# A change to a kernel

A Trainium2 kernel in raw Bass. Each change is traced through the code before it is run; then its result is given, and at the end why.

## The inputs

From the reference program:

~~~python
kernel_name = 'mk_seq_postln_d2_jaxref_r8_896d1f'
~~~

The reference program's inputs, by name, type and shape:

~~~text
L0_attn_x: float32 [32, 256, 128]
L0_attn_w_qkv: float32 [128, 384]
L0_attn_b_qkv: float32 [384]
L0_attn_a_q: float32 [8, 16]
L0_attn_b_q: float32 [16, 8]
L0_attn_a_v: float32 [8, 16]
L0_attn_b_v: float32 [16, 8]
L0_attn_w_proj: float32 [128, 128]
L0_attn_b_proj: float32 [128]
L0_ffn_gate_w: float32 [8, 128]
L0_ffn_w1: float32 [8, 128, 128]
L0_ffn_b1: float32 [8, 128]
L0_ffn_w2: float32 [8, 128, 128]
L0_ffn_b2: float32 [8, 128]
L1_attn_w_qkv: float32 [128, 384]
L1_attn_w_proj: float32 [128, 128]
L1_ffn_signatures_raw: float32 [64, 128]
L1_ffn_knot_values: float32 [8]
L1_ffn_temperature: float32 [1]
L1_ffn_compress_w1: float32 [128, 32]
L1_ffn_compress_b1: float32 [32]
L1_ffn_compress_w2: float32 [32, 2]
L1_ffn_compress_b2: float32 [2]
L1_ffn_spline_w1: float32 [64, 2, 16]
L1_ffn_spline_b1: float32 [64, 16]
L1_ffn_spline_w2: float32 [64, 16, 1]
L1_ffn_spline_b2: float32 [64, 1]
L1_ffn_directions: float32 [64, 128]
L1_ffn_norm_gamma: float32 [128]
L1_ffn_norm_beta: float32 [128]
L1_ffn_output_scale: float32 [1]
~~~

## The kernel

This version passes the check below. Parts that the changes do not touch are left out, as marked.

~~~python
from contextlib import ExitStack
import concourse.bass as bass
import numpy as np
from concourse import mybir
F32 = mybir.dt.float32
BF16 = mybir.dt.bfloat16
I32 = mybir.dt.int32
ALU = mybir.AluOpType
ACT = mybir.ActivationFunctionType
AX_X = mybir.AxisListType.X
P = 128
B, N, C = 32, 256, 128
H, D = 16, 8
# ... lines 14 to 19 left out
PARTS = 3
KROWS = PARTS * PARTS * D
MROWS = 2
# ... lines 23 to 25 left out
SLOTS = 3
# ... lines 27 to 36 left out
DEPTH = 5
# ... lines 38 to 43 left out
    def has(self, lag):
        return self.loop or 0 <= self.off - lag < self.total
    def seq(self, lag, k=1, c=0):
        return self.i * (self.slots * k) + (k * (self.off - lag) + c)
    def slot(self, lag):
        return (self.off - lag) % self.slots
    def turn(self, lag, k=16, c=0):
        return self.i * k + (k * ((self.off - lag) // self.slots + 1) + c)
def apart(eng, mem):
    eng.sem_inc(mem["apart"], 1)
def wait(eng, sem, value):
    if not isinstance(value, int) or value > 0:
        eng.wait_ge(sem, value)
def pipeline(eng, step, slots=SLOTS, depth=DEPTH, total=B, ahead=1):
    first = depth
    loops = (total - ahead - first) // slots
    for s in range(first):
        step(Step(0, s, slots, total))
    with eng.Fori(0, loops) as i:
        for r in range(slots):
            step(Step(i, first + r, slots, total))
    for s in range(first + slots * loops, total + depth - 1):
        step(Step(0, s, slots, total))
def attention(nc, name, mem, causal, x_dram, lora, rope):
    at = AT[name]
    x_all, wqk, wv, wo, bqk, bv, bo = (mem[k] for k in ("x_all", "wqk", "wv", "wo", "bqk", "bv", "bo"))
    ident, ident_h, mask_qk, mask_kq = (mem[k] for k in ("ident", "ident_h", "mask_qk", "mask_kq"))
# ... lines 71 to 73 left out
    with ExitStack() as ctx:
        def sb(label, shape, dt=F32):
            return ctx.enter_context(nc.sbuf_tensor(f"{name}_{label}", shape, dt))
        def sem(label):
            return nc.alloc_semaphore(name=f"{name}_{label}")
        scratch = nc.dram_tensor(f"{name}_scratch", (SLOTS, K_BLOCK + 2 * PARTS - 1, P, N), BF16, kind="Internal").ap()
        x_in, q_st, k_st, v_sb = (mem[k] for k in ("x_in", "q_st", "k_st", "v_sb"))
        xT = sb("xT", [P, SLOTS, N])
# ... lines 82 to 113 left out
        xT_ready, qk_ready, v_ready, rows_ready, mT_ready, cols_ready, pv_ready, o_ready, onT_ready, y_ready = (
            sem(x) for x in ("xT_ready", "qk_ready", "v_ready", "rows_ready", "mT_ready", "cols_ready", "pv_ready",
                             "o_ready", "onT_ready", "y_ready"))
        xT_kept, qk_kept, v_kept, max_kept, mhi_kept, mparts_kept, mT_kept, probs_kept, oT_kept = (
            sem(x) for x in ("xT_kept", "qk_kept", "v_kept", "max_kept", "mhi_kept", "mparts_kept", "mT_kept",
# ... lines 119 to 135 left out
        def _(sp):
            def load_x(st, lag):
                wait(sp, xT_ready, st.seq(lag, c=1 - SLOTS))
# ... lines 139 to 141 left out
            def step(st):
# ... lines 143 to 148 left out
                if st.has(1):
# ... lines 150 to 152 left out
                    wait(sp, cols_ready, st.seq(SLOTS + 1, H, H))
                    for j in range(PARTS):
                        rows = slice(PARTS * D * j, PARTS * D * (j + 1))
# ... lines 156 to 159 left out
                if st.has(2) and x_dram is not None:
                    sp.dma_start(x_all[:, bass.ds(st.seq(2, TB), TB), :],
                                 x_dram[:, bass.ds(st.seq(2, TB), TB), :]).then_inc(x_old_loaded[st.slot(2)], 16)
# ... lines 163 to 166 left out
                if st.has(0):
# ... lines 168 to 170 left out
                    wait(sp, q_stacked[sl], st.turn(SLOTS, 16 * STACKS))
                    apart(sp, mem)
                    wait(sp, k_stacked[sl], st.turn(SLOTS, 16 * STACKS))
# ... lines 174 to 181 left out
        def _(pool):
            def step(st):
                if st.has(4) and x_dram is not None:
                    wait(pool, y_kept, st.seq(4))
# ... lines 186 to 235 left out
        def _(act):
            def step(st):
                for n in range(H):
                    if st.has(3):
                        u, j = n // 4, n % 4
                        act.wait_ge(cols_ready, st.seq(3, H, n + 1))
                        if j == 0:
                            wait(act, pv_ready, st.seq(3, 4, u + 1 - PROBS))
                        nc.scalar.activation(probs_of(st, 3, u)[:, j, 0:W], col_ps[:, n % 2, 0:W], ACT.Exp,
                                             scale=scale).then_inc(probs_kept, 1)
                    if n == at["act_xT"] and st.has(0):
                        act.wait_ge(xT_ready, st.seq(0, c=1))
                        wait(act, v_ready, st.seq(SLOTS, c=1))
                        nc.scalar.copy(xT[:, st.slot(0), :], in_ps[:, 0:N]).then_inc(xT_kept, 1)
# ... lines 250 to 255 left out
                    for s in range(2):
                        if n == at["act_qk"][s] and st.has(0):
                            if s == 0:
                                act.wait_ge(qk_ready, st.seq(0, c=1))
                                wait(act, rest_kept, st.seq(0))
# ... lines 261 to 264 left out
                            if lora:
                                nc.scalar.activation(qk[:, s, :], in_ps[:, s * N:(s + 1) * N], ACT.Identity,
                                                     bias=bqk[:, s:s + 1]).then_inc(qk_kept, 1)
                            else:
                                nc.scalar.copy(qk[:, s, :], in_ps[:, s * N:(s + 1) * N]).then_inc(qk_kept, 1)
                    for g in range(2):
                        if n == at["act_oT"][g] and st.has(4):
                            act.wait_ge(pv_ready, st.seq(4, 4, 4))
                            wait(act, o_ready, st.seq(4))
                            nc.scalar.copy(oT_sb[:, g * N:(g + 1) * N], out_ps[:, g * N:(g + 1) * N])\
                                .then_inc(oT_kept, 1)
                    if n == at["act_onT"] and st.has(4):
                        act.wait_ge(onT_ready, st.seq(4, c=1))
                        wait(act, y_ready, st.seq(4))
                        nc.scalar.copy(onT_sb[:, :], fin_ps[:, 0:N]).then_inc(onT_kept, 1)
# ... lines 280 to 287 left out
        def _(dve):
            def row_max(st, u):
                p, t = u // TB, u % TB
                if u % NH == 0:
                    wait(dve, mparts_kept, st.seq(2, 2, u // NH - 1))
# ... lines 293 to 298 left out
            def split_max(st, g):
                dve.wait_ge(max_kept, st.seq(2, UNITS, UNITS // 2 * (g + 1)))
                wait(dve, mT_ready, st.seq(3, 2, g + 1))
# ... lines 302 to 306 left out
            def keep_v(st):
                dve.wait_ge(v_ready, st.seq(2, c=1))
                wait(dve, pv_ready, st.seq(2 + SLOTS, 4, 4))
# ... lines 310 to 317 left out
            def normalise_o(st):
                dve.wait_ge(o_ready, st.seq(4, c=1))
                wait(dve, onT_ready, st.seq(4))
# ... lines 321 to 329 left out
            def add_residual(st):
# ... lines 331 to 336 left out
                if name in LN_ON_POOL:
                    wait(dve, ln_kept, st.seq(4, TB))
# ... lines 339 to 376 left out
        def _(pe):
            def transpose_x(st):
# ... lines 379 to 385 left out
                last.then_inc(xT_ready, 1)
# ... lines 387 to 399 left out
            def project_qk(st):
                pe.wait_ge(xT_kept, st.seq(0, c=1))
# ... lines 402 to 436 left out
            def score_rows(st, u):
# ... lines 438 to 442 left out
                wait(pe, max_kept, st.seq(2, UNITS, u + 1 - ROW_BANKS))
# ... lines 444 to 455 left out
            def score_cols(st, n):
# ... lines 457 to 461 left out
                wait(pe, probs_kept, st.seq(3, H, n - 1))
                bank = col_ps[:, n % 2, :]
                rows = KROWS + MROWS
# ... lines 465 to 474 left out
            def sum_values(st, lag, u):
                g, a = u // 2, u % 2
                if u == 0:
                    wait(pe, oT_kept, st.seq(lag, 2))
                    pe.wait_ge(v_kept, st.seq(lag, TB, TB))
                pe.wait_ge(probs_kept, st.seq(lag, H, 4 * u + 4))
                for t in range(TB):
                    first = t * P if causal else 0
                    for j in range(4):
                        h = head(4 * u + j)
                        last = nc.tensor.matmul(out_ps[32 * j:32 * j + 32, g * N + first:(g + 1) * N],
# ... lines 486 to 488 left out
                                                skip_group_check=True)
# ... lines 490 to 521 left out
GT = 8
# ... lines 523 to 527 left out
def moe(nc, mem, w):
    x_all, x_mid, ident = mem["x_all"], mem["x_mid"], mem["ident"]
    with ExitStack() as ctx:
        def sb(label, shape, dt=F32):
            return ctx.enter_context(nc.sbuf_tensor(f"moe_{label}", shape, dt))
        def sem(label):
            return nc.alloc_semaphore(name=f"moe_{label}")
# ... lines 535 to 539 left out
        xT = sb("xT", [P, 2, GT * P])
# ... lines 541 to 574 left out
        xT_ready, xT_kept, gates_ready, gates_kept, logits_ready, logits_kept = (
            sem(x) for x in ("xT_ready", "xT_kept", "gates_ready", "gates_kept", "logits_ready", "logits_kept"))
# ... lines 577 to 583 left out
        exT_ready, exT_kept, h_ready, pre_kept, h_kept, hT_ready, hT_kept, y_ready = (
            sem(x) for x in ("exT_ready", "exT_kept", "h_ready", "pre_kept", "h_kept", "hT_ready", "hT_kept",
# ... lines 586 to 588 left out
        def measure(dve, st, group, counted):
            tiles, j = bass.ds(group * GT, GT), st.slot(0)
# ... lines 591 to 598 left out
            nc.vector.tensor_copy(mean[:, tiles], mv[:, j, :, 0]).then_inc(mean_kept, 1)
            nc.vector.tensor_scalar(var[:, tiles], mv[:, j, :, 1], EPS, None, ALU.add).then_inc(var_kept, 1)
        with nc.Block() as block:
            @block.sync
            def _(sp):
                def step(st):
                    if st.has(0):
                        j = st.slot(0)
                        wait(sp, xT_ready, st.seq(1))
# ... lines 608 to 611 left out
            def _(pool):
# ... lines 613 to 617 left out
                def step(st):
                    if st.has(0):
                        pool.wait_ge(var_kept, st.seq(0, c=1))
                        tiles = bass.ds(st.seq(0, GT), GT)
# ... lines 622 to 630 left out
            def _(pe):
                def step(st):
                    if st.has(0):
                        j = st.slot(0)
                        pe.wait_ge(xs_loaded[j], st.turn(0))
                        wait(pe, xT_kept, st.seq(1, 2))
# ... lines 637 to 639 left out
                        last.then_inc(xT_ready, 1)
                    if st.has(1):
# ... lines 642 to 644 left out
                        pe.wait_ge(xT_kept, st.seq(1, 2, 2))
                        wait(pe, gates_kept, st.seq(2))
                        for g in range(4):
                            last = nc.tensor.matmul(g_ps[32 * g:32 * g + 32, j, 0:2 * P], gate_T[:, :],
                                                    xT[:, j, 2 * g * P:(2 * g + 2) * P], start=True, stop=True,
                                                    skip_group_check=True)
                        last.then_inc(gates_ready, 1)
                    if st.has(2):
                        j = st.slot(2)
                        pe.wait_ge(gates_kept, st.seq(2, c=1))
                        wait(pe, logits_kept, st.seq(3))
# ... lines 656 to 664 left out
            def _(act):
# ... lines 666 to 668 left out
                def step(st):
                    if st.has(0):
                        j = st.slot(0)
                        act.wait_ge(xT_ready, st.seq(0, c=1))
                        wait(act, gates_ready, st.seq(1))
                        for b in range(2):
                            nc.scalar.copy(xT[:, j, b * 512:(b + 1) * 512], t_ps[:, j, b, :]).then_inc(xT_kept, 1)
                    if st.has(1):
                        j = st.slot(1)
                        act.wait_ge(gates_ready, st.seq(1, c=1))
                        wait(act, logits_ready, st.seq(2))
                        nc.scalar.copy(gates_sb[:, j, :], g_ps[:, j, 0:2 * P]).then_inc(gates_kept, 1)
# ... lines 681 to 684 left out
                with act.Fori(0, LN_SPLIT) as i:
                    for t in range(GT):
                        tile = bass.ds(i * GT + t, 1)
                        nc.scalar.activation(x_mid[:, tile, :].rearrange("p t c -> p (t c)"),
                                             x_all[:, tile, :].rearrange("p t c -> p (t c)"), ACT.Identity,
                                             bias=shift[:, tile], scale=rstd[:, tile]).then_inc(ln_kept, 1)
            @block.vector
            def _(dve):
# ... lines 693 to 744 left out
                with dve.Fori(LN_SPLIT, GROUPS) as i:
                    for t in range(GT):
                        tile = bass.ds(i * GT + t, 1)
# ... lines 748 to 752 left out
        with nc.Block() as block:
            @block.sync
            def _(sp):
                with sp.If(sp.value_load(flag[0:1, 0:1], min_val=0, max_val=1) > 0):
                    for n, k in enumerate(("1", "2")):
# ... lines 758 to 760 left out
                        sp.dma_start(e_b[:, n, :, :].rearrange("p e c -> p (e c)"),
                                     bass.AP(b.tensor, b.offset, [[0, P], [1, E * C]])).then_inc(e_loaded, 16)
                    with sp.Fori(0, TILES // MT) as g:
                        sp.wait_ge(experts_done, g + FREE)
                        sp.dma_start(e_x[:, :, :], x_all[:, bass.ds(g * MT, MT), :]).then_inc(e_x_loaded, 16)
# ... lines 766 to 769 left out
            def _(pe):
                with pe.If(pe.value_load(flag[0:1, 0:1], min_val=0, max_val=1) > 0):
                    for s in (h_ready, hT_ready, y_ready):
                        pe.sem_inc(s, FREE)
                    pe.wait_ge(e_loaded, 64)
                    for n in range(2):
                        for half in range(2):
# ... lines 777 to 779 left out
                            for q in range(E // 2):
                                last = nc.tensor.transpose(t_ps[:, 0, k % 2, q * P:(q + 1) * P],
                                                           e_w[:, n, half * E // 2 + q, :], ident[:, :])
                            last.then_inc(ewT_ready, 1)
                    pe.wait_ge(ewT_kept, 4)
                    with pe.Fori(0, TILES // MT) as g:
                        pe.wait_ge(e_x_loaded, g * 16 + 16)
                        pe.wait_ge(exT_kept, g + FREE)
                        for t in range(MT):
                            last = nc.tensor.transpose(t_ps[:, 0, 0, t * P:(t + 1) * P], e_x[:, t, :], ident[:, :])
                        last.then_inc(exT_ready, 1)
                        pe.wait_ge(exT_kept, g + (1 + FREE))
                        apart(pe, mem)
                        with pe.Fori(0, E) as e:
                            pe.wait_ge(pre_kept, g * E + e + FREE)
                            for t in range(MT):
                                last = nc.tensor.matmul(t_ps[:, 0, 1, t * P:(t + 1) * P], e_xT[:, t * P:(t + 1) * P],
                                                        e_wT[:, 0, bass.ds(e, 1), :].rearrange("p e c -> p (e c)"),
                                                        start=True, stop=True)
                            last.then_inc(h_ready, 1)
                            pe.wait_ge(h_kept, g * E + (e + (1 + FREE)))
                            pe.wait_ge(hT_kept, g * E + e + FREE)
                            for t in range(MT):
                                last = nc.tensor.transpose(t_ps[:, 1, 0, t * P:(t + 1) * P], e_h[:, t, :],
                                                           ident[:, :])
# ... lines 805 to 807 left out
                            for t in range(MT):
                                last = nc.tensor.matmul(t_ps[:, 1, 1, t * P:(t + 1) * P], e_hT[:, t * P:(t + 1) * P],
                                                        e_wT[:, 1, bass.ds(e, 1), :].rearrange("p e c -> p (e c)"),
# ... lines 811 to 825 left out
            def _(act):
                with act.If(act.value_load(flag[0:1, 0:1], min_val=0, max_val=1) > 0):
                    for s in (exT_kept, h_kept, hT_kept):
                        act.sem_inc(s, FREE)
                    for k in range(4):
                        act.wait_ge(ewT_ready, k + 1)
                        nc.scalar.copy(e_wT[:, k // 2, k % 2 * 4:k % 2 * 4 + 4, :].rearrange("p e c -> p (e c)"),
                                       t_ps[:, 0, k % 2, :]).then_inc(ewT_kept, 1)
                    with act.Fori(0, TILES // MT) as g:
                        act.wait_ge(exT_ready, g + 1)
                        act.wait_ge(h_ready, g * E + FREE)
                        nc.scalar.copy(e_xT[:, :], t_ps[:, 0, 0, :]).then_inc(exT_kept, 1)
                        with act.Fori(0, E) as e:
                            act.wait_ge(pre_kept, g * E + (e + (1 + FREE)))
                            act.wait_ge(hT_ready, g * E + e + FREE)
                            nc.scalar.activation(e_h[:, :, :], e_pre[:, :, :], ACT.Silu).then_inc(h_kept, 1)
                            act.wait_ge(hT_ready, g * E + (e + (1 + FREE)))
                            act.wait_ge(y_ready, g * E + e + FREE)
                            nc.scalar.copy(e_hT[:, :], t_ps[:, 1, 0, :]).then_inc(hT_kept, 1)
# ... lines 845 to 848 left out
            def _(dve):
                with dve.If(dve.value_load(flag[0:1, 0:1], min_val=0, max_val=1) > 0):
# ... lines 851 to 860 left out
                    with dve.Fori(0, TILES // MT) as g:
# ... lines 862 to 864 left out
                        apart(dve, mem)
                        with dve.Fori(0, E) as e:
                            dve.wait_ge(h_ready, g * E + (e + (1 + FREE)))
                            dve.wait_ge(h_kept, g * E + e + FREE)
                            nc.vector.tensor_tensor(
                                e_pre[:, :, :], t_ps[:, 0, 1, :].rearrange("p (t c) -> p t c", c=C),
                                e_b[:, 0, bass.ds(e, 1), :].broadcast_to([P, MT, C]), ALU.add).then_inc(pre_kept, 1)
                            dve.wait_ge(y_ready, g * E + (e + (1 + FREE)))
                            nc.vector.tensor_tensor(
                                e_y[:, :, :], t_ps[:, 1, 1, :].rearrange("p (t c) -> p t c", c=C),
                                e_b[:, 1, bass.ds(e, 1), :].broadcast_to([P, MT, C]), ALU.add).then_inc(y_kept, 1)
                            dve.wait_ge(y_kept, g * E + (e + (1 + FREE)))
                            for t in range(MT):
                                nc.vector.scalar_tensor_tensor(
                                    out=e_acc[:, t, :], in0=e_y[:, t, :],
                                    scalar=weight[:, bass.ds(g * MT + t, 1), bass.ds(e, 1)].rearrange(
# ... lines 881 to 884 left out
                        nc.vector.tensor_tensor(x_all[:, bass.ds(g * MT, MT), :], x_all[:, bass.ds(g * MT, MT), :],
# ... lines 886 to 891 left out
                    with dve.Fori(0, TILES) as t:
                        tile = bass.ds(t, 1)
# ... lines 894 to 900 left out
NT = 64
TPC = 8
NC = NT // TPC
COMP = 32
GRID = 16
KNOTS = 8
W1, B1, W2, B2, DIR = 0, 2 * GRID, 3 * GRID, 4 * GRID, 4 * GRID + 1
TABLE = DIR + C
NS = NC + NT
AT_H = P - COMP
SG = 4
# ... lines 912 to 918 stand in the diff
    sigs, cb1, cw2, table = (mem[k] for k in ("sigs", "cb1", "cw2", "table"))
# ... lines 920 to 932 stand in the diff
                       (W2, w["L1_ffn_spline_w2"].rearrange("t g one -> t (g one)")),
                       (B2, w["L1_ffn_spline_b2"]), (DIR, w["L1_ffn_directions"])):
            eng.dma_start(table[rows, at:at + of.shape[1]], of).then_inc(mem["ffn_loaded"], 16)
def spline_tables(nc, dve, mem, tmp, chain):
    above, below, sums, table_rest = tmp
    rawT, knots, rises, temp, sigs, table, table_hm, table_l, out_scale = (
        mem[k] for k in ("rawT", "knots", "rises", "temp", "sigs", "table", "table_hm", "table_l", "out_scale"))
# ... lines 940 to 944 left out
    dve.wait_ge(mem["ffn_loaded"], 16 * SPLINE_LOADS)
# ... lines 946 to 949 left out
    then(nc.vector.tensor_tensor(sigs[:, NC:NS], rawT[:, :], above[:, :], ALU.add))
    by_tile = sigs[:, NC:NS].rearrange("p (c t) -> p t c", t=TPC)
# ... lines 952 to 956 left out
    then(nc.vector.tensor_tensor(sigs[:, 0:NC], above[:, 0:NC], below[:, 0:NC], ALU.subtract))
# ... lines 958 to 968 left out
def spline_ffn(nc, mem, w, out_tiles):
    x_all, ident, ident_h = mem["x_mid"], mem["ident"], mem["ident_h"]
    knots, rises, temp, sigs, cb1, cw2, cb2, table_hm, table_l, gamma, beta = (
        mem[k] for k in ("knots", "rises", "temp", "sigs", "cb1", "cw2", "cb2", "table_hm", "table_l", "gamma",
                         "beta"))
    x_beta = mem["x_all"]
    with ExitStack() as ctx:
        def sb(label, shape, dt=F32):
            return ctx.enter_context(nc.sbuf_tensor(f"ffn_{label}", shape, dt))
        def sem(label):
            return nc.alloc_semaphore(name=f"ffn_{label}")
# ... lines 980 to 988 stand in the diff
        onehot = sb("onehot", [P, TILES, 2, NT], BF16)
        value, pos, low, val, rise, equal, score, cluster, local = (
            sb(x, [P, TILES, TPC]) for x in ("value", "pos", "low", "val", "rise", "equal", "score", "cluster",
                                            "local"))
        top = sb("top", [P, TILES])
        equals = [equal] + [sb(f"equal{n}", [P, TILES, TPC]) for n in (1, 2)]
        ohT = sb("ohT", [P, SPLINE_SLOTS, RG * P], BF16)
        rows = sb("rows", [P, SPLINE_SLOTS, RG, TABLE])
        bent = sb("bent", [P, 2, RG, GRID])
        mag = sb("mag", [P, RG])
        y = sb("y", [P, SPLINE_SLOTS, RG, C])
        z = sb("z", [P, SPLINE_SLOTS, RG, C])
        stats = sb("stats", [P, 2, RG, 6])
        mv = sb("mv", [P, 2, RG, 2])
        var = sb("var", [P, 2, RG])
        rstd = sb("rstd", [P, SPLINE_SLOTS, 2, RG])
# ... lines 1005 to 1025 stand in the diff
                    if st.has(0):
                        j = st.slot(0)
                        wait(sp, xT_ready, st.seq(1))
                        sp.dma_start(xs[:, j, :, :], x_all[:, bass.ds(st.seq(0, SG), SG), :])\
                            .then_inc(xs_loaded[j], 16)
                scored(sp, step)
            @block.gpsimd
            def _(pool):
# ... lines 1034 to 1038 left out
                with pool.Fori(0, TILES // RG) as i:
                    tiles = bass.ds(i * RG, RG)
                    nc.gpsimd.tensor_tensor(x_beta[:, tiles, :], x_all[:, tiles, :],
# ... lines 1042 to 1044 left out
            def _(pe):
                def step(st):
                    if st.has(0):
                        j = st.slot(0)
                        pe.wait_ge(xs_loaded[j], st.turn(0))
                        wait(pe, xT_kept, st.seq(1))
                        for t in range(SG):
                            last = nc.tensor.transpose(t_ps[:, j, t * P:(t + 1) * P], xs[:, j, t, :], ident[:, :])
                        last.then_inc(xT_ready, 1)
                    if st.has(1):
# ... lines 1055 to 1083 stand in the diff
                def step(st):
# ... lines 1085 to 1103 stand in the diff
                for k in range(2):
                    act.wait_ge(pos_ready, k + 1)
                    nc.scalar.activation(pos[:, :, :], value[:, :, :], ACT.Exp).then_inc(exp_kept, 1)
            @block.vector
            def _(dve):
                done = [0]
                def issue(ins):
                    ins.then_inc(chain, 1)
                    done[0] += 1
                    return done[0]
                def then(ins):
# ... lines 1115 to 1134 stand in the diff
                    return ap.unsqueeze(2).broadcast_to([P, TILES, TPC])
                def calibrate(of, k):
                    nc.vector.tensor_scalar(value[:, :, :], of, temp[:, :], 88.0, ALU.mult, ALU.min)\
                        .then_inc(pos_ready, 1)
                    dve.wait_ge(exp_kept, k + 1)
                    then(nc.vector.tensor_scalar(pos[:, :, :], pos[:, :, :], 1.0, None, ALU.add))
# ... lines 1141 to 1179 left out
                then(nc.vector.tensor_tensor(big[:, :, :].rearrange("p n (c t) -> p n c t", c=NC),
                                             scores[:, :, NC:NS].rearrange("p n (c t) -> p n c t", c=NC),
# ... lines 1182 to 1200 left out
        def steps(eng, step):
            pipeline(eng, step, SPLINE_SLOTS, SPLINE_DEPTH, BENT_GROUPS, 0)
        with nc.psum_tensor("ffn_o_ps", [P, SPLINE_SLOTS, 512], F32) as o_ps, \
                nc.psum_tensor("ffn_r_ps", [P, RG // 2, 512], F32) as r_ps, nc.Block() as block:
            @block.sync
            def _(sp):
                def step(st):
                    if st.has(5):
                        sp.wait_ge(o_kept, st.seq(5, RG, RG))
                        tiles = bass.ds(st.seq(5, RG), RG)
                        sp.dma_start(out_tiles[:, tiles, :], x_all[:, tiles, :]).then_inc(stored, 16)
# ... lines 1212 to 1214 left out
            def _(pe):
                def step(st):
                    if st.has(0):
                        b = st.slot(0)
                        wait(pe, ohT_kept, st.seq(SPLINE_SLOTS, c=1))
                        for t in range(RG):
                            last = nc.tensor.transpose(
                                o_ps[:, b, t * P // 2:(t + 1) * P // 2].bitcast(BF16),
                                onehot[:, bass.ds(st.seq(0, RG, t), 1), :, :].rearrange("p n k t -> p (n k t)"),
# ... lines 1224 to 1226 left out
                        wait(pe, rows_kept, st.seq(0, RG // 2))
                        for t in range(RG):
                            to = r_ps[:, t // 2, t % 2 * TABLE:(t % 2 + 1) * TABLE]
                            one = ohT[:, st.slot(0), t * P:(t + 1) * P]
                            nc.tensor.matmul(to, one, table_hm[:, :], start=True, stop=False)
                            last = nc.tensor.matmul(to, one, table_l[:, :], start=False, stop=True)
# ... lines 1233 to 1235 left out
            def _(act):
                def step(st):
                    if st.has(0):
                        sl = st.slot(0)
                        act.wait_ge(ohT_ready, st.seq(0, c=1))
                        nc.scalar.copy(ohT[:, sl, :], o_ps[:, sl, 0:RG * P // 2].bitcast(BF16)).then_inc(ohT_kept, 1)
                    if st.has(2):
                        sl = st.slot(2)
                        act.wait_ge(shift_kept, st.seq(1))
                        wait(act, o_kept, st.seq(2 + SPLINE_SLOTS, RG, RG))
                        for t in range(RG):
                            nc.scalar.activation(z[:, sl, t, :], y[:, sl, t, :], ACT.Identity,
                                                 bias=shift[:, st.slot(1), 0, t:t + 1],
                                                 scale=rstd[:, st.slot(1), 0, t:t + 1]).then_inc(norm_kept, 1)
                    if st.has(0):
                        sl = st.slot(0)
                        act.wait_ge(rows_ready, st.seq(0, c=1))
                        wait(act, y_kept, st.seq(SPLINE_SLOTS, RG, RG))
                        for b in range(RG // 2):
                            nc.scalar.copy(rows[:, sl, 2 * b:2 * b + 2, :].rearrange("p t n -> p (t n)"),
                                           r_ps[:, b, 0:2 * TABLE]).then_inc(rows_kept, 1)
                    if st.has(5):
                        act.wait_ge(shift_kept, st.seq(1))
                        for t in range(RG):
                            x = x_all[:, bass.ds(st.seq(5, RG, t), 1), :].rearrange("p t c -> p (t c)")
                            nc.scalar.activation(x, z[:, st.slot(5), t, :], ACT.Identity,
                                                 bias=shift[:, st.slot(1), 1, t:t + 1],
# ... lines 1263 to 1265 left out
            def _(pool):
                def step(st):
                    if st.has(3):
# ... lines 1269 to 1276 left out
                        nc.gpsimd.tensor_tensor(z[:, sl, :, :], z[:, sl, :, :],
                                                x_beta[:, bass.ds(st.seq(3, RG), RG), :], ALU.add)\
# ... lines 1279 to 1286 left out
            def _(dve):
# ... lines 1288 to 1290 left out
                def moments(st, lag, k):
                    dve.wait_ge(stats_kept[k], st.seq(lag, RG, RG))
                    apart(dve, mem)
# ... lines 1294 to 1305 left out
                def step(st):
                    sl = st.slot(1)
                    if st.has(1):
                        dve.wait_ge(rows_kept, st.seq(1, RG // 2, RG // 2))
                        for k in range(2):
                            nc.vector.tensor_tensor(bent[:, k, :, :], rows[:, sl, :, W1 + k * GRID:W1 + (k + 1) * GRID],
# ... lines 1312 to 1326 left out
                        nc.vector.tensor_tensor(mag[:, :], mag[:, :], rows[:, sl, :, B2], ALU.add).then_inc(mag_kept, 1)
# ... lines 1328 to 1330 left out
                    if st.has(1):
                        wait(dve, norm_kept, st.seq(1 + SPLINE_SLOTS, RG, RG))
                        for t in range(RG):
                            nc.vector.scalar_tensor_tensor(
                                out=y[:, sl, t, :], in0=rows[:, sl, t, DIR:TABLE], scalar=mag[:, t:t + 1],
                                in1=x_all[:, bass.ds(st.seq(1, RG, t), 1), :].rearrange("p t c -> p (t c)"),
# ... lines 1337 to 1349 left out
def prepare(nc, mem, w):
    with ExitStack() as ctx:
        def sb(label, shape, dt=F32):
            return ctx.enter_context(nc.sbuf_tensor(f"prep_{label}", shape, dt))
        def sem(label):
            return nc.alloc_semaphore(name=f"prep_{label}")
# ... lines 1356 to 1370 left out
        ps = ctx.enter_context(nc.psum_tensor("prep_ps", [P, 4, 512], F32))
# ... lines 1372 to 1380 left out
        def _(sp):
# ... lines 1382 to 1386 left out
            bias = w["L0_attn_b_qkv"].rearrange("(s f one) -> s f one", s=3, one=1)
            sp.dma_start(b_col[:, 0:1], bias[0]).then_inc(loaded, 16)
            sp.dma_start(b_col[:, 1:2], bias[2]).then_inc(loaded, 16)
            sp.dma_start(b_col[:, 2:3], bias[1]).then_inc(loaded, 16)
# ... lines 1391 to 1395 left out
            sp.dma_start(mem["bo0"][:, :], bass.AP(bo.tensor, bo.offset, [[0, P], [1, C]])).then_inc(loaded_late, 16)
# ... lines 1397 to 1406 left out
        def _(pool):
            for t in (mem["ident"], mem["ident_h"], mem["mask_qk"], mem["mask_kq"]):
                nc.gpsimd.memset(t[:], 0.0).then_inc(zeroed, 1)
            nc.gpsimd.memset(diagonal[:, :], 1.0).then_inc(zeroed, 1)
            nc.gpsimd.memset(mem["sigs"][:, :], 0.0).then_inc(zeroed, 1)
            nc.gpsimd.memset(mem["cw2"][:, :], 0.0).then_inc(zeroed, 1)
# ... lines 1413 to 1415 left out
            for t in (mem["ident"], mem["ident_h"]):
# ... lines 1417 to 1433 left out
            for a in range(2):
                one = v_sb[:, :, :, :].rearrange("p s t (q c) -> p (s t q) c", c=64)[:, :, 41 * a + D:41 * a + D + 1]
                nc.gpsimd.memset(one, 1.0).then_inc(cleared, 1)
        @block.vector
        def _(dve):
# ... lines 1439 to 1455 left out
            nc.vector.tensor_tensor(g_q[:, :].rearrange("p (d h) -> p d h", d=D),
                                    lora[:, 0, :].rearrange(heads_last, d=D),
                                    mem["ident"][:, :].rearrange(heads_last, d=D), ALU.add).then_inc(folded, 1)
            nc.vector.tensor_tensor(g_v[:, :], lora[:, 1, :], mem["ident"][:, :], ALU.add).then_inc(folded, 1)
            nc.vector.tensor_copy(by_feature[:, :].rearrange("p (d h) -> p d h", d=D),
                                  mem["ident"][:, :].rearrange(heads_last, d=D)).then_inc(folded, 1)
# ... lines 1462 to 1475 left out
        def _(pe):
# ... lines 1477 to 1482 left out
            for s, of in enumerate((0, 2)):
                last = nc.tensor.transpose(ps[:, 2, s * P:(s + 1) * P], w_raw[0][:, of, :], mem["ident"][:, :])
# ... lines 1485 to 1494 left out
            nc.tensor.transpose(ps[:, 0, 2 * P:2 * P + NT], raw[:, :], mem["ident"][0:NT, 0:NT])\
                .then_inc(rawT_ready, 1)
def build(nc, w, out):
    with ExitStack() as ctx:
        def sb(label, shape, dt=F32):
            return ctx.enter_context(nc.sbuf_tensor(label, shape, dt))
        mem = {"x_all": sb("x_all", [P, TILES, C]), "x_mid": sb("x_mid", [P, TILES, C]),
               "ident": sb("ident", [P, P]), "ident_h": sb("ident_h", [P, P], BF16),
               "mask_qk": sb("mask_qk", [P, 2, P], BF16), "mask_kq": sb("mask_kq", [P, 2, P], BF16),
               "cos": sb("cos", [P, N]), "sin": sb("sin", [P, N]),
               "minus_half": sb("minus_half", [P, TILES])}
        for n in range(2):
            mem |= {f"wqk{n}": sb(f"wqk{n}", [P, 2, P]), f"wv{n}": sb(f"wv{n}", [P, C]), f"wo{n}": sb(f"wo{n}", [P, C])}
        mem |= {"bqk0": sb("bqk0", [P, 2]), "bv0": sb("bv0", [P, C]), "bo0": sb("bo0", [P, C])}
# ... lines 1509 to 1515 stand in the diff
                "gamma": sb("gamma", [P, C]), "beta": sb("beta", [P, C]), "out_scale": sb("out_scale", [P, 1])}
        mem["ffn_loaded"] = ctx.enter_context(nc.semaphore("ffn_loaded"))
        mem["apart"] = ctx.enter_context(nc.semaphore("apart"))
        mem["x_loaded"] = [ctx.enter_context(nc.semaphore(f"x_loaded{j}")) for j in range(SLOTS)]
        w = dict(w, x_tiles=w["L0_attn_x"].rearrange("b (t p) c -> p (b t) c", p=P))
        def layer(n):
            return mem | {"x_all": mem["x_mid"] if n else mem["x_all"]} | {k: mem.get(f"{k}{n}") for k in ("wqk", "wv", "wo", "bqk", "bv", "bo")}
        out_tiles = out.rearrange("b (t p) c -> p (b t) c", p=P)
        with ExitStack() as shared:
            def held(label, shape, dt=F32):
                return shared.enter_context(nc.sbuf_tensor(label, shape, dt))
# ... lines 1527 to 1557 left out
~~~

## The check

Each version is built for the chip and then run in the instruction-level simulator with its race detector on. The run must end, and the outputs must be finite and agree with the reference within bounds. A version can fail by a data race, a semaphore race, a deadlock, NaN or inf, wrong values, a read of memory that it has not written, or a refusal by the build. The simulator fills memory that was never written with NaN and refuses most reads of bytes that still belong to an earlier tile.

## Change 1, to the kernel above

~~~diff
--- before.py
+++ after.py
@@ -912,7 +912,7 @@
 RG = 4
 SPLINE_SLOTS = 4
 SPLINE_DEPTH = 6
-SPLINE_LOADS = 9 + 2 * 5
+SPLINE_LOADS = 7 + 2 * SG + 2 * 5
 def load_spline(eng, mem, w):
     def wide(ap, n):
         return bass.AP(ap.tensor, ap.offset, [[0, P], [1, n]])
@@ -920,13 +920,16 @@
     for to, of in ((mem["knots"][:, :], wide(w["L1_ffn_knot_values"], KNOTS)),
                    (mem["temp"][:, :], wide(w["L1_ffn_temperature"], 1)),
                    (sigs[:, AT_H:P], w["L1_ffn_compress_w1"]),
-                   (cb1[AT_H:P, :], w["L1_ffn_compress_b1"].rearrange("(n one) -> n one", one=1)),
-                   (cw2[AT_H:P, 0:2], w["L1_ffn_compress_w2"]),
                    (mem["cb2"][:, :], wide(w["L1_ffn_compress_b2"], 2)),
                    (mem["gamma"][:, :], wide(w["L1_ffn_norm_gamma"], C)),
                    (mem["beta"][:, :], wide(w["L1_ffn_norm_beta"], C)),
                    (mem["out_scale"][:, :], wide(w["L1_ffn_output_scale"], 1))):
         eng.dma_start(to, of).then_inc(mem["ffn_loaded"], 16)
+    for t in range(SG):
+        rows = slice(COMP * t, COMP * (t + 1))
+        eng.dma_start(cb1[rows, :], w["L1_ffn_compress_b1"].rearrange("(n one) -> n one", one=1))\
+            .then_inc(mem["ffn_loaded"], 16)
+        eng.dma_start(cw2[rows, 2 * t:2 * t + 2], w["L1_ffn_compress_w2"]).then_inc(mem["ffn_loaded"], 16)
     for half in range(2):
         rows = slice(half * NT, (half + 1) * NT)
         for at, of in ((W1, w["L1_ffn_spline_w1"].rearrange("t i g -> t (i g)")), (B1, w["L1_ffn_spline_b1"]),
@@ -980,9 +983,7 @@
         rank = sb("rank", [P, TPC])
         xs = sb("xs", [P, 2, SG, C])
         xT = sb("xT", [P, 2, SG * P])
-        sT = sb("sT", [NS, 2, SG * P])
-        hT = sb("hT", [P, 2, SG * P])
-        compT = sb("compT", [P, 2, P])
+        hT = sb("hT", [P, 2, P])
         scores = sb("scores", [P, TILES, NS])
         comp = sb("comp", [P, TILES, 2])
         big = sb("big", [P, TILES, NT])
@@ -1005,21 +1006,19 @@
         shift = sb("shift", [P, SPLINE_SLOTS, 2, RG])
         consts, chain = sem("consts"), sem("chain")
         xs_loaded = [sem(f"xs_loaded{j}") for j in range(2)]
-        xT_ready, xT_kept, products_ready, h_kept, sT_kept = (
-            sem(x) for x in ("xT_ready", "xT_kept", "products_ready", "h_kept", "sT_kept"))
-        compT_ready, compT_kept, scores_ready, scores_kept = (
-            sem(x) for x in ("compT_ready", "compT_kept", "scores_ready", "scores_kept"))
+        xT_ready, xT_kept, h_ready, h_kept = (sem(x) for x in ("xT_ready", "xT_kept", "h_ready", "h_kept"))
+        scores_ready, scores_kept, hidden_ready, hidden_kept = (
+            sem(x) for x in ("scores_ready", "scores_kept", "hidden_ready", "hidden_kept"))
         x_beta_kept, mv_cleared = sem("x_beta_kept"), sem("mv_cleared")
         pos_ready, exp_kept, comp_ready, comp_kept = (
             sem(x) for x in ("pos_ready", "exp_kept", "comp_ready", "comp_kept"))
         SPLINE_GROUPS = TILES // SG
         def scored(eng, step):
-            pipeline(eng, step, 2, 5, SPLINE_GROUPS, 0)
+            pipeline(eng, step, 2, 4, SPLINE_GROUPS, 0)
         with nc.psum_tensor("ffn_t_ps", [P, 2, 512], F32) as t_ps, \
-                nc.psum_tensor("ffn_p_ps", [P, 2, 512], F32) as p_ps, \
+                nc.psum_tensor("ffn_h_ps", [P, 2, 512], F32) as h_ps, \
                 nc.psum_tensor("ffn_c_ps", [P, 2, 512], F32) as c_ps, \
                 nc.psum_tensor("ffn_s_ps", [P, 2, 512], F32) as s_ps, nc.Block() as block:
-            COMP_AT = SG * NS
             @block.sync
             def _(sp):
                 def step(st):
@@ -1055,29 +1054,22 @@
                         j = st.slot(1)
                         pe.wait_ge(xT_kept, st.seq(1, c=1))
                         wait(pe, h_kept, st.seq(2))
-                        wait(pe, sT_kept, st.seq(2))
-                        nc.tensor.matmul(p_ps[:, j, :], sigs[:, :], xT[:, j, :], start=True, stop=True)\
-                            .then_inc(products_ready, 1)
+                        for t in range(SG):
+                            last = nc.tensor.matmul(h_ps[COMP * t:COMP * (t + 1), j, 0:P], sigs[:, AT_H:P],
+                                                    xT[:, j, t * P:(t + 1) * P], start=True, stop=True,
+                                                    skip_group_check=True)
+                        last.then_inc(h_ready, 1)
+                        wait(pe, scores_kept, st.seq(2))
+                        for t in range(SG):
+                            last = nc.tensor.matmul(s_ps[:, j, t * NS:(t + 1) * NS], xT[:, j, t * P:(t + 1) * P],
+                                                    sigs[:, 0:NS], start=True, stop=True)
+                        last.then_inc(scores_ready, 1)
                     if st.has(2):
                         j = st.slot(2)
                         pe.wait_ge(h_kept, st.seq(2, c=1))
-                        wait(pe, compT_kept, st.seq(3))
-                        apart(pe, mem)
-                        for t in range(SG):
-                            last = nc.tensor.matmul(c_ps[32 * t:32 * t + 32, j, 0:P], cw2[AT_H:P, :],
-                                                    hT[AT_H:P, j, t * P:(t + 1) * P], start=True, stop=True,
-                                                    tile_position=(AT_H, 32 * t), skip_group_check=True)
-                        last.then_inc(compT_ready, 1)
-                    if st.has(3):
-                        j = st.slot(3)
-                        pe.wait_ge(sT_kept, st.seq(3, c=1))
-                        pe.wait_ge(compT_kept, st.seq(3, c=1))
-                        wait(pe, scores_kept, st.seq(4, 2))
-                        for t in range(SG):
-                            nc.tensor.transpose(s_ps[:, j, t * NS:(t + 1) * NS], sT[:, j, t * P:(t + 1) * P],
-                                                ident[0:NS, 0:NS])
-                        nc.tensor.transpose(s_ps[:, j, COMP_AT:COMP_AT + P], compT[:, j, :], ident[:, :])\
-                            .then_inc(scores_ready, 1)
+                        wait(pe, hidden_kept, st.seq(3))
+                        nc.tensor.matmul(c_ps[:, j, 0:2 * SG], hT[:, j, :], cw2[:, :], start=True, stop=True)\
+                            .then_inc(hidden_ready, 1)
                 scored(pe, step)
             @block.scalar
             def _(act):
@@ -1085,19 +1077,14 @@
                     if st.has(0):
                         j = st.slot(0)
                         act.wait_ge(xT_ready, st.seq(0, c=1))
-                        wait(act, products_ready, st.seq(1))
+                        wait(act, scores_ready, st.seq(1))
                         nc.scalar.copy(xT[:, j, :], t_ps[:, j, :]).then_inc(xT_kept, 1)
                     if st.has(1):
                         j = st.slot(1)
-                        act.wait_ge(products_ready, st.seq(1, c=1))
-                        wait(act, compT_ready, st.seq(2))
-                        nc.scalar.activation(hT[AT_H:P, j, :], p_ps[AT_H:P, j, :], ACT.Gelu, bias=cb1[AT_H:P, :])\
+                        act.wait_ge(h_ready, st.seq(1, c=1))
+                        wait(act, hidden_ready, st.seq(2))
+                        nc.scalar.activation(hT[:, j, :], h_ps[:, j, 0:P], ACT.Gelu, bias=cb1[:, :])\
                             .then_inc(h_kept, 1)
-                    if st.has(2):
-                        j = st.slot(2)
-                        act.wait_ge(compT_ready, st.seq(2, c=1))
-                        wait(act, scores_ready, st.seq(3))
-                        nc.scalar.copy(compT[:, j, :], c_ps[:, j, 0:P]).then_inc(compT_kept, 1)
                 scored(act, step)
                 act.wait_ge(comp_ready, 1)
                 nc.scalar.activation(comp[:, :, :], comp[:, :, :], ACT.Tanh).then_inc(comp_kept, 1)
@@ -1115,20 +1102,19 @@
                     dve.wait_ge(chain, issue(ins))
                 dve.wait_ge(consts, TPC)
                 def step(st):
-                    if st.has(3):
-                        j, tiles = st.slot(3), bass.ds(st.seq(3, SG), SG)
-                        dve.wait_ge(scores_ready, st.seq(3, c=1))
+                    if st.has(1):
+                        j, tiles = st.slot(1), bass.ds(st.seq(1, SG), SG)
+                        dve.wait_ge(scores_ready, st.seq(1, c=1))
                         nc.vector.tensor_copy(scores[:, tiles, :].rearrange("p t n -> p (t n)"),
-                                              s_ps[:, j, 0:COMP_AT]).then_inc(scores_kept, 1)
-                        nc.vector.tensor_copy(comp[:, tiles, :], s_ps[:, j, COMP_AT:COMP_AT + P].rearrange(
-                            "p (t m) -> p t m", m=32)[:, :, 0:2]).then_inc(scores_kept, 1)
-                    if st.has(1):
-                        j = st.slot(1)
-                        dve.wait_ge(products_ready, st.seq(1, c=1))
-                        wait(dve, scores_ready, st.seq(2))
-                        nc.vector.tensor_copy(sT[:, j, :], p_ps[0:NS, j, :]).then_inc(sT_kept, 1)
+                                              s_ps[:, j, 0:SG * NS]).then_inc(scores_kept, 1)
+                    if st.has(2):
+                        j, tiles = st.slot(2), bass.ds(st.seq(2, SG), SG)
+                        dve.wait_ge(hidden_ready, st.seq(2, c=1))
+                        nc.vector.tensor_copy(comp[:, tiles, :], c_ps[:, j, 0:2 * SG].rearrange(
+                            "p (t m) -> p t m", m=2)).then_inc(hidden_kept, 1)
                 scored(dve, step)
-                dve.wait_ge(scores_kept, 2 * SPLINE_GROUPS)
+                dve.wait_ge(scores_kept, SPLINE_GROUPS)
+                dve.wait_ge(hidden_kept, SPLINE_GROUPS)
                 nc.vector.tensor_tensor(comp[:, :, :], comp[:, :, :], cb2[:, :].unsqueeze(1).broadcast_to([P, TILES, 2]),
                                         ALU.add).then_inc(comp_ready, 1)
                 def over(ap):
@@ -1509,7 +1495,7 @@
         mem |= {"rawT": sb("rawT", [P, NT]), "knots": sb("knots", [P, KNOTS]), "temp": sb("temp", [P, 1]),
                 "sigs": sb("sigs", [P, P]),
                 "cb1": sb("cb1", [P, 1]),
-                "cw2": sb("cw2", [P, 32]),
+                "cw2": sb("cw2", [P, 2 * SG]),
                 "cb2": sb("cb2", [P, 2]),
                 "table": sb("table", [P, TABLE]), "table_hm": sb("table_hm", [P, TABLE], BF16),
                 "table_l": sb("table_l", [P, TABLE], BF16), "rises": sb("rises", [P, KNOTS - 1]),
~~~

### Trace

1. The hunks in order.
 - SPLINE_LOADS goes from 19 to 7 + 8 + 10 = 25. `cb1` and `cw2` leave the load list, and a loop over `SG` fills `cb1[rows, :]` and `cw2[rows, 2*t:2*t+2]`.
 - Buffers: `sT` and `compT` go, and `hT` shrinks to [P, 2, P].
 - Semaphores become `h_ready, h_kept, scores_ready, scores_kept, hidden_ready, hidden_kept`. Depth is 4 instead of 5, and `p_ps` becomes `h_ps`.
 - PE: four matmuls into `h_ps` quadrants, four into `s_ps`, one into `c_ps`. One `apart` is removed.
 - ACT: the xT copy waits on `scores_ready`, Gelu covers 128 partitions, and the compT copy is gone.
 - DVE: scores are copied at lag 1 and comp at lag 2. The final waits are 16 and 16.
 - `cw2` becomes [P, 8].

2. Load count. The remaining list holds knots, temp, sigs, cb2, gamma, beta and out_scale, which is 7. The new loop issues 2 transfers for each of 4 tiles, so 8. The halves issue 2 × 5 = 10. The total is 25, and the DVE waits for `16 * SPLINE_LOADS` = 400, which is every increment. `SG = 4` stands above `RG`, so the name exists when SPLINE_LOADS is computed. The Trainium skill's DMA page says only the full count means all data landed, and 400 is the full count.

3. Are `cw2` and `cb1` completely written before use? `cb1` rows 0:32, 32:64, 64:96 and 96:128 are all loaded. `cw2` off-diagonal bytes come from `nc.gpsimd.memset(mem["cw2"][:, :], 0.0)`, which follows the new shape [P, 8]. Could a load land before the memset? The wait of the loading engine is in left-out lines. The number of memsets on `zeroed` is unchanged, and the old `cw2[AT_H:P, 0:2]` load overlapped that same single memset instruction, so the version that passed had to order them. The new loads come from the same function call and touch disjoint blocks of each other. Nothing printed breaks the order.

4. Shapes and legality.
 - `h_ps[32t:32t+32, j, 0:P]` takes lhsT `sigs[:, 96:128]` (K=128, M=32) and rhs [128, 128], giving [32, 128]. Output starts are 0, 32, 64 and 96, which the tensor page allows for column tiles. No `tile_position` is given. The moe `g_ps[32 * g:32 * g + 32, ...]` call has the same operand form.
 - `s_ps[:, j, 72t:72t+72]` takes lhsT `xT` [128, 128] and rhs `sigs[:, 0:72]`. The last column is 288, under 512, so it stays in one bank.
 - `c_ps[:, j, 0:8]` takes lhsT `hT[:, j, :]` [128, 128] and rhs [128, 8].
 - Eight banks are used in total: four tensors of two.

5. Does a `start=True` spoil anything? On the PSUM page it clears bits, not data, over bank × quadrants. Every group is one matmul with start and stop, so nothing accumulates afterwards. The four score matmuls write disjoint columns, and their data survive.

6. Values. scores[token, n] = sum over c of x[token, c]·sigs[c, n], as the former product plus transpose gave. For comp, out[token, 2t+m] = sum over k of hT[32t+k, token]·cw2[32t+k, 2t+m]. Other blocks multiply by zero and finite Gelu values. The copy `"p (t m) -> p t m"` with m=2 gives [P, 4, 2], matching `comp[:, tiles, :]`. Gelu's bias at partition 32t+k is b1[k], as required.

7. Pipeline bounds. Tiles are 64, so groups are 16. first = 4 and loops = (16 − 4)//2 = 6, so the loop covers s = 4..15 and the tail s = 16, 17, 18. The greatest lag with work is 2, so group 15 finishes at s = 17. Inside the loop `has` is always true, and all lags are valid from s = 4 to 15. `turn(0)` at off 4 is 16·3 = 48, the third load of slot 0 (groups 0, 2, 4); at off 5 it is 48 for slot 1. The smallest loop value, `seq(3)` at s = 4, is 1.

8. PE at step s.
 - Transpose of group s waits `xT_kept` ≥ s−1, so group s−2 has left the `t_ps` slot.
 - Group s−1 waits `xT_kept` ≥ s and `h_kept` ≥ s−2. Group s−3 has therefore left `h_ps` slot (s−1)%2, while ACT can only be reading the other bank.
 - `scores_kept` ≥ s−2 frees the `s_ps` bank in the same way.
 - Group s−2 waits `h_kept` ≥ s−1 and `hidden_kept` ≥ s−3. Group s−4 has left the `c_ps` bank.
 
 At s = 5: group 4 in slot 0 needs `h_kept` ≥ 3 (groups 0..2), and group 3 in slot 1 needs `hidden_kept` ≥ 2 (groups 0, 1). Both match slot reuse.

9. ACT and reuse of `xT`. At s it waits `xT_ready` ≥ s+1 and `scores_ready` ≥ s−1, so scores of group s−2 are done. Does that also cover the h matmuls that read `xT`? They are issued before the score matmuls on PE, and the tensor page states matmuls start and complete in program order. Gelu of group s−1 waits `h_ready` ≥ s and `hidden_ready` ≥ s−2, so group s−3 has been read out of that `hT` slot. All 128 partitions of `h_ps[:, j, 0:P]` have been written by the four quadrant matmuls before `h_ready`.

10. Is there a cycle?
 - PE step s needs ACT step s−1 (`xT_kept` ≥ s, `h_kept` ≥ s−1), and DVE step s−2 for `scores_kept` and for `hidden_kept` ≥ s−3.
 - ACT step s−1 needs PE step s−1's transpose and h matmuls, `scores_ready` ≥ s−2 from PE step s−2, and `hidden_ready` ≥ s−3 from PE step s−2.
 - DVE step s−1 needs `scores_ready` ≥ s−1 and `hidden_ready` ≥ s−2, both raised by PE step s−1.
 
 PE step s−1 raises both `h_ready` and `scores_ready` before any wait on ACT step s. All edges go backwards, so no cycle forms. The tail at s = 16 works: PE processes groups 15 and 14, and s = 17 finishes 15.

11. Final DVE counts. `scores_kept` gets one increment per group, 16, where it had 32. `hidden_kept` gets 16. Both waits stand before the `comp` add, so that add and later uses of `scores` see completed copies.

12. The removed `apart(pe, mem)`. Did it guard the pair `h_kept` seq(2, c=1) and a seq(3) wait? The moe PE code issues `pe.wait_ge(gates_kept, st.seq(2, c=1))` then `wait(pe, logits_kept, st.seq(3))`, the same lag pair, and no `apart` is printed directly after it, though lines follow unseen. No printed wait uses `apart`, so its value strands nobody. The reason for it is not printed; it may have belonged to the matmul with an explicit `tile_position`.

13. Leftovers. `COMP_AT`, `sT`, `compT`, `products_ready` and `p_ps` have no printed use remaining. The name `ffn_h_ready` differs from the `moe_` one by prefix. SBUF use falls.

14. Weighing. No fault was found on the printed lines. The riskiest new access is ACT overwriting `xT[:, j, :]` while two kinds of matmul read it. It closes at `wait(act, scores_ready, st.seq(1))` with PE's in-order completion. The remaining doubt is in the unprinted order of memset and loads and in the dropped `apart`. The forecast is that the version passes.

Verdict before the run: it passes the check (chance of passing: 88 in 100).

### Result

The version passed the check. It also gave the right result on a Trainium2 chip.

## Why change 1 passed

A near version failed with a data race:

~~~text
PsumBankConflict: PSUM bank conflict (core 0): PE WRITE(ffn_s_ps) and the earlier DVE READ(ffn_s_ps) both use PSUM bank 6, partitions 0-31, and nothing orders them: the earlier instruction is DVE instruction #2221 and engine PE is only synchronized with DVE instructions through #2220.
Prior Instruction I-11127 : DVE TensorCopy wait:S[ffn_scores_ready]>=1 out=[dt.float32@ffn_scores_set:[[4608, 128], [1, 288]]] in=[dt.float32@ffn_s_ps_set:[[1024, 128], [1, 288]]]  update:S[ffn_scores_kept]++1
[cut]
~~~

From that version to this one:

~~~diff
--- before.py
+++ after.py
@@ -1054,5 +1054,5 @@
                         j = st.slot(1)
                         pe.wait_ge(xT_kept, st.seq(1, c=1))
-                        wait(pe, h_kept, st.seq(3))
+                        wait(pe, h_kept, st.seq(2))
                         for t in range(SG):
                             last = nc.tensor.matmul(h_ps[COMP * t:COMP * (t + 1), j, 0:P], sigs[:, AT_H:P],
@@ -1060,5 +1060,5 @@
                                                     skip_group_check=True)
                         last.then_inc(h_ready, 1)
-                        wait(pe, scores_kept, st.seq(3))
+                        wait(pe, scores_kept, st.seq(2))
                         for t in range(SG):
                             last = nc.tensor.matmul(s_ps[:, j, t * NS:(t + 1) * NS], xT[:, j, t * P:(t + 1) * P],
@@ -1068,5 +1068,5 @@
                         j = st.slot(2)
                         pe.wait_ge(h_kept, st.seq(2, c=1))
-                        wait(pe, hidden_kept, st.seq(4))
+                        wait(pe, hidden_kept, st.seq(3))
                         nc.tensor.matmul(c_ps[:, j, 0:2 * SG], hT[:, j, :], cw2[:, :], start=True, stop=True)\
                             .then_inc(hidden_ready, 1)
@@ -1078,10 +1078,10 @@
                         j = st.slot(0)
                         act.wait_ge(xT_ready, st.seq(0, c=1))
-                        wait(act, scores_ready, st.seq(2))
+                        wait(act, scores_ready, st.seq(1))
                         nc.scalar.copy(xT[:, j, :], t_ps[:, j, :]).then_inc(xT_kept, 1)
                     if st.has(1):
                         j = st.slot(1)
                         act.wait_ge(h_ready, st.seq(1, c=1))
-                        wait(act, hidden_ready, st.seq(3))
+                        wait(act, hidden_ready, st.seq(2))
                         nc.scalar.activation(hT[:, j, :], h_ps[:, j, 0:P], ACT.Gelu, bias=cb1[:, :])\
                             .then_inc(h_kept, 1)
~~~

The easiest place to break is two-slot reuse of `s_ps`. At step s the PE writes group s−1 into slot (s−1)%2, last used by group s−3. The bank is free only when `scores_kept` has reached s−2. `wait(pe, scores_kept, st.seq(2))` asks for exactly that; DVE raises it with the copy out of `s_ps`.

The near version waited on `st.seq(3)`, one group too weak. The message names PE WRITE(ffn_s_ps) against the DVE copy that waited on `ffn_scores_ready` ≥ 1, which is the group 0 copy. The colliding write is group 2 at s = 3, the first to reuse that bank: `st.seq(3)` is 0 there and no wait is issued, while from s = 4 on the wait would already cover the group 0 copy. With two banks per tensor in the printed order, bank 6 is slot 0 of `s_ps`. In this version `st.seq(2)` is 1 there and orders that copy first.

The other four differing waits follow the same rule, each counting through the group that last used the slot: s−2 for `h_kept`, s−3 for `hidden_kept`, s−1 for `scores_ready` and s−2 for `hidden_ready`. Each looser one alone is not run.

The rule comes from code and message: the wait must cover the group two before, which used the same slot. The Trainium skill's PSUM page adds that two engines on one bank and quadrant must be kept apart. `scores_ready` also covers the h matmuls reading `xT`, since matmuls complete in program order.

The trace in hindsight. The forecast was right. Step 8 decided it, by counting the slot reuse of `h_ps`, `s_ps` and `c_ps`; step 9 did the same for `xT` and `hT`. Step 3 rested on left-out lines for the order of the memset and the loads into `cw2`, and step 12 left the reason for the removed `apart(pe, mem)` open. The simulator result settles both for this check; the right result on the chip is one run, and shows no harm there from either.

To carry over. When a change moves pipeline stages to other lags over two slots, recount each reuse wait: unless another wait that it has passed already covers that group, a producer at lag L must wait for the consumer's count of group s−L−2, which is `st.seq(L + 1)` here, since `st.seq(L + 2)` then leaves the bank unguarded, as it did for `s_ps`.
